# A change to a kernel

A Trainium2 kernel in raw Bass. Each change is traced through the code before it is run; then its result is given, and at the end why.

## The inputs

From the reference program:

~~~python
kernel_name = 'mk_prb_d1_jaxref_r8_f1bb26'
_drawn_inputs = setup_inputs
def setup_inputs(seed: int=0):
    np.random.seed(seed)
    _w = jnp.asarray
    def _L0_attn_setup():
        import jax, jax.numpy as jnp
        import numpy as np
        B, S, DM = (2, 256, 256)
        H, KVH, HD = (16, 4, 128)
        REP = H // KVH
        ROPE_BASE = 10000.0
        EPS = 1e-06
        def _rope_tables(seq_len, dim):
            inv_freq = 1.0 / ROPE_BASE ** (jnp.arange(0, dim, 2, dtype=jnp.float32) / dim)
            t = jnp.arange(seq_len, dtype=jnp.float32)
            freqs = jnp.outer(t, inv_freq)
            emb = jnp.concatenate([freqs, freqs], -1)
            return (jnp.cos(emb), jnp.sin(emb))
        def _rotate_half(x):
            d = x.shape[-1] // 2
            return jnp.concatenate([-x[..., d:], x[..., :d]], axis=-1)
        key = jax.random.key(seed)
        k0, k1, k2, k3, k4 = jax.random.split(key, 5)
        w = lambda k, o, i: jax.random.normal(k, (o, i), jnp.float32) * (1.0 / np.sqrt(i))
        return {'x': jax.random.normal(k0, (B, S, DM), jnp.float32), 'Wq': w(k1, H * HD, DM), 'Wk': w(k2, KVH * HD, DM), 'Wv': w(k3, KVH * HD, DM), 'Wo': w(k4, DM, H * HD)}
    _L0_attn_in = _L0_attn_setup()
    def _L0_ffn_setup():
        import jax, jax.numpy as jnp
        import numpy as np
        D_MODEL = 256
        D_EXPERT = 1024
        EPS = 1e-08
        def ternary_quant(w):
            scale = jnp.mean(jnp.abs(w)) + EPS
            q = jnp.clip(jnp.round(w / scale), -1.0, 1.0) * scale
            return w + jax.lax.stop_gradient(q - w)
        key = jax.random.key(seed)
        k_x, k_up, k_gate, k_down = jax.random.split(key, 4)
        std_in = 1.0 / np.sqrt(D_MODEL)
        std_exp = 1.0 / np.sqrt(D_EXPERT)
        return {'x': jax.random.normal(k_x, (4, 256, D_MODEL), dtype=jnp.float32), 'W_up': jax.random.normal(k_up, (D_EXPERT, D_MODEL), dtype=jnp.float32) * std_in, 'W_gate': jax.random.normal(k_gate, (D_EXPERT, D_MODEL), dtype=jnp.float32) * std_in, 'W_down': jax.random.normal(k_down, (D_MODEL, D_EXPERT), dtype=jnp.float32) * std_exp}
    _L0_ffn_in = _L0_ffn_setup()
    _d = {'L0_attn_x': _L0_attn_in['x'], 'L0_attn_Wq': _L0_attn_in['Wq'], 'L0_attn_Wk': _L0_attn_in['Wk'], 'L0_attn_Wv': _L0_attn_in['Wv'], 'L0_attn_Wo': _L0_attn_in['Wo'], 'L0_ffn_W_up': _L0_ffn_in['W_up'], 'L0_ffn_W_gate': _L0_ffn_in['W_gate'], 'L0_ffn_W_down': _L0_ffn_in['W_down']}
    _x0 = _d['L0_attn_x']
    _d['L0_attn_x'] = jax.random.normal(jax.random.fold_in(jax.random.key(seed), 1), (2, 512, 256), dtype=_x0.dtype)
    del _x0
    return _d
def setup_inputs(seed=0):
    import zlib
    import numpy as np
    out = dict(_drawn_inputs(seed))
    spreads = {}
    factors = {'L0_attn_Wq': 26.54, 'L0_attn_Wk': 20.29}
    for name, (base, spread) in spreads.items():
        noise = np.random.default_rng([zlib.crc32(name.encode()), seed]).standard_normal(out[name].shape)
        drawn = base * np.exp(spread * noise) if base else spread * noise
        out[name] = jnp.asarray(drawn.astype(out[name].dtype))
    for name, factor in factors.items():
        out[name] = (out[name] * factor).astype(out[name].dtype)
    return out
~~~

## The kernel

This version passes the check below. Parts that the changes do not touch are left out, as marked.

~~~python
from contextlib import ExitStack
import concourse.bass as bass
import numpy as np
from concourse import mybir
F32 = mybir.dt.float32
F32R = mybir.dt.float32r
ALU = mybir.AluOpType
ACT = mybir.ActivationFunctionType
P = 128
B, S, DM = 2, 512, 256
H, KVH, HD = 16, 4, 128
REP = H // KVH
FF = 1024
CT = DM // P
NC = S // P
TILES = B * NC
UNITS = TILES * KVH
FT = FF // P
KV = KVH * HD
# ... lines 20 to 23 left out
W_K = 0
W_V = W_K + CT * KV
W_Q = W_V + CT * KV
W_O = W_Q + CT * H * HD
W_ALL = W_O + H * DM
W_CHUNK = CT * KV
W_CHUNKS = W_ALL // W_CHUNK
T_UP, T_GATE, T_DOWN = 0, CT * FF, 2 * CT * FF
T_ALL = 3 * CT * FF
FFN_STEPS = B * FT
# ... lines 34 to 43 stand in the diff
    if c is None:
        if count > 0:
            engine.wait_ge(sem, count + start)
    else:
        assert count + start > 0
        engine.wait_ge(sem, c * per_round + count + start)
def tile_of(slot):
    return slot // KVH
def proj_index(tile, what):
    return 6 * tile + {"k": 0, "v": 1}.get(what, 2 + what if isinstance(what, int) else 0)
# ... lines 54 to 63 stand in the diff
    return 0 <= k < UNITS
def has_state(tile):
    return 0 <= tile < TILES - B
def splits_state(tile):
    return -B <= tile < TILES - B
def build(nc, x, w_attn, w_ffn, consts, out):
    with ExitStack() as ctx:
        def sem(name):
# ... lines 72 to 78 stand in the diff
        used = {"r": 0, "f": 0}
        def take(region, words):
            at = used[region]
            used[region] += words
            return (region_r if region == "r" else region_f)[:, at:at + words]
        w_split = take("r", 2 * W_ALL).rearrange("p (s n) -> p s n", s=2)
        xt_split = take("r", 2 * CT * B * S).rearrange("p (s c t) -> p s c t", s=2, c=CT)
        shared_r = take("r", 20 * KV)
        tern = shared_r[:, 0:T_ALL]
        o_split = shared_r[:, 0:4 * KV].rearrange("p (s r n) -> p s r n", s=2, r=2)
        by_tile = shared_r[:, 4 * KV:].rearrange("p (r w s n) -> p w s r n", r=2, w=4, s=2)[:, :, :, ::-1]
        v_split, kt_split, k_split, state_split = (by_tile[:, i] for i in range(4))
        assert T_ALL == 12 * KV
        qt_split = take("r", 4 * KV).rearrange("p (s r n) -> p s r n", s=2, r=2)
        p_split = take("r", 4 * KV).rearrange("p (s r n) -> p s r n", s=2, r=2)
        hid_split = p_split
        x_stat = take("r", 2 * 2 * CT * P).rearrange("p (r s c t) -> p r s c t", r=2, s=2, c=CT)
# ... lines 96 to 109 stand in the diff
        mask = const_f[:, 2 * NC * HD:2 * NC * HD + P]
        ident = const_f[:, 2 * NC * HD + P:2 * NC * HD + 2 * P]
        ones_f = const_f[:, 2 * NC * HD + 2 * P:2 * NC * HD + 3 * P]
        stats = small[:, 0:6 * TILES].rearrange("p (t n) -> p t n", t=TILES)
        moments = small[:, 48:48 + 2 * TILES].rearrange("p (t n) -> p t n", t=TILES)
        var, root, rstd, newton = (small[:, 64 + 8 * i:72 + 8 * i] for i in range(4))
        abs_sum = small[:, 96:102]
        scale, thresh, neg_thresh = small[:, 102:105], small[:, 105:108], small[:, 108:111]
# ... lines 118 to 120 left out
        bank = ctx.enter_context(nc.psum_tensor("bank", [P, 8, 512], F32))
        ps_total = [bank[:, i, 0:1] for i in (2, 3, 0)]
        ps_xt = [bank[:, i, :] for i in (0, 1, 5, 6)]
        ps_up, ps_gate = bank[:, 2, :], bank[:, 3, :]
        ps_ffn = bank[:, 4:8:3, :].rearrange("p a (h n) -> p a h n", h=2)
        ps_proj, ps_score = bank[:, 0:2, :], bank[:, 2:4, :]
        ps_o, ps_tr, ps_sum, ps_y = bank[:, 4, :], bank[:, 5, :], bank[:, 6, :], bank[:, 7, :]
        x_loaded = [sem(f"x_loaded{b}") for b in range(B)]
# ... lines 129 to 132 left out
        xn_done = [sem(f"xn_done{b}") for b in range(B)]
        abs_done, total_done, tern_step = sem("abs_done"), sem("total_done"), sem("tern_step")
        above = [sem(f"above{w}") for w in range(3)]
        tern_done = [sem(f"tern_done{w}") for w in range(3)]
        xt_done, xt_hi, xt_ready = sem("xt_done"), sem("xt_hi"), sem("xt_ready")
        flags_done = sem("flags_done")
        up_done = sem("up_done")
        gate_done, silu_done, hid_done = sem("gate_done"), sem("silu_done"), sem("hid_done")
        hid_hi, hid_ready, down_done = sem("hid_hi"), sem("hid_ready"), sem("down_done")
        ffn_added, w_hi, w_ready = sem("ffn_added"), sem("w_hi"), sem("w_ready")
        inc_done, inc_read = sem("inc_done"), sem("inc_read")
        x_stat_loaded = [sem(f"x_stat_loaded{r}") for r in range(2)]
        zeroed = sem("zeroed")
        projected, proj_read = sem("projected"), sem("proj_read")
        rotated, clipped, exped = sem("rotated"), sem("clipped"), sem("exped")
# ... lines 148 to 150 left out
        transposed, tr_hi, tr_ready = sem("transposed"), sem("tr_hi"), sem("tr_ready")
        sum_done, sum_read = sem("sum_done"), sem("sum_read")
        scored, masked, p_hi, p_ready = sem("scored"), sem("masked"), sem("p_hi"), sem("p_ready")
        o_done, o_hi, o_copied, o_ready = sem("o_done"), sem("o_hi"), sem("o_copied"), sem("o_ready")
        state_hi, state_ready = sem("state_hi"), sem("state_ready")
        y_done, y_half, out_ready, out_stored = sem("y_done"), sem("y_half"), sem("out_ready"), sem("out_stored")
# ... lines 157 to 162 stand in the diff
            out_v = out.rearrange("b (c p) n -> b p c n", p=P)
            n_const = 2 * NC * HD
            for b in range(B):
                sp.dma_start(acc[:, b * NC:(b + 1) * NC], x_in[b]).then_inc(x_loaded[b], 16)
            sp.dma_start(t_raw[:, T_UP:T_GATE], w_ffn[:, T_UP:T_GATE]).then_inc(t_loaded[0], 16)
            sp.dma_start(const_f[:, n_const:], consts[:, n_const:]).then_inc(ident_loaded, 16)
            sp.dma_start(t_raw[:, T_GATE:T_DOWN], w_ffn[:, T_GATE:T_DOWN]).then_inc(t_loaded[1], 16)
            sp.dma_start(t_raw[:, T_DOWN:], w_ffn[:, T_DOWN:]).then_inc(t_loaded[2], 16)
            sp.dma_start(const_f[:, 0:n_const], consts[:, 0:n_const]).then_inc(consts_loaded, 16)
            sp.wait_ge(xt_done, B * CT)
            for i in range(2):
                sp.dma_start(w_raw[:, i], w_attn[:, i * W_CHUNK:(i + 1) * W_CHUNK]).then_inc(w_loaded[i], 16)
            def load_x_stat(c, tile):
                r = tile % 2
                wait_round(sp, projected, c, 6 * 2, proj_index(tile - 2, 3) + 1)
                chunk = tile // B if c is None else c + tile // B
# ... lines 179 to 181 left out
            def store(c, tile):
                wait_round(sp, out_ready, c, 2, tile + 1, START)
                chunk = tile // B if c is None else c + tile // B
# ... lines 185 to 190 left out
            with sp.Fori(0, W_CHUNKS // 2 - 1) as pair:
                for r in range(2):
                    sp.wait_ge(w_ready, pair * 2 + r + 1)
# ... lines 194 to 201 left out
            sp.wait_ge(out_stored, 16 * TILES)
        @block.tensor
        def _(pe):
            for counter in (sum_done, inc_done, o_done, y_done):
                pe.sem_inc(counter, START)
            def total(w):
                pe.wait_ge(abs_done, 2 * w + 2)
                for i in range(2):
                    mm = nc.tensor.matmul(ps_total[w], ones_f, abs_sum[:, 2 * w + i:2 * w + i + 1],
                                          start=(i == 0), stop=(i == 1))
                mm.then_inc(total_done, 1)
            def transpose_xn(b):
                pe.wait_ge(xn_done[b], NC)
                for half in range(CT):
                    for t in range(NC):
# ... lines 217 to 242 stand in the diff
                    pe.wait_ge(ffn_added, b)
                pe.wait_ge(hid_ready, b * FT + j + 1)
                for lo in range(2):
                    for t in range(NC):
                        mm = nc.tensor.matmul(ps_ffn[:, t // 2, t % 2], hid_split[:, lo, j % 2, t * P:(t + 1) * P],
                                              tern[:, T_DOWN + j * DM:T_DOWN + (j + 1) * DM],
                                              start=(j == 0 and lo == 0 and t % 2 == 0),
                                              stop=(j == FT - 1 and lo == 1), skip_group_check=True)
                mm.then_inc(down_done, 1)
            def project(c, tile, what):
                r = tile % 2
                n = proj_index(tile, what)
                if what == "k":
                    wait_round(pe, x_stat_loaded[r], c, 16, 16 * (tile // 2 + 1))
                wait_round(pe, proj_read, c, 12, n - 1)
                if what in ("k", "v"):
                    col = W_K if what == "k" else W_V
                    chunk = 0 if what == "k" else 1
                else:
                    col, chunk = W_Q + what * CT * KV, 2 + what
                if c is None and tile == 0:
                    pe.wait_ge(w_ready, chunk + 1)
                passes = [(s, w, half) for half in range(CT) for s, w in ((0, 0), (0, 1), (1, 0))]
                for i, (s, w, half) in enumerate(passes):
                    at = col + half * KV
                    mm = nc.tensor.matmul(ps_proj[:, n % 2], x_stat[:, r, s, half],
                                          w_split[:, w, at:at + KV], start=(i == 0), stop=(i == len(passes) - 1))
                mm.then_inc(projected, 1)
            def transpose(c, tile, what):
                if what == "k":
                    wait_round(pe, k_formed, c, 2, tile + 1)
                    src = k_feat
                else:
                    wait_round(pe, normed, c, 8, KVH * tile + what + 1)
                    src = q_feat[:, what % 2]
                n = rope_index(tile, what)
                wait_round(pe, tr_ready, c, 10, n)
                for h in range(REP):
                    mm = nc.tensor.transpose(ps_tr[:, h * P:(h + 1) * P], src[:, h * P:(h + 1) * P], ident)
                mm.then_inc(transposed, 1)
            def slot(c, k):
                tile, g = tile_of(k), k % KVH
                r, kr = tile % 2, k % 2
                if is_unit(k):
                    wait_round(pe, tr_ready, c, 10, rope_index(tile, g) + 1)
                    wait_round(pe, masked, c, 8, k - 1, START)
                    for i, (s, m) in enumerate(((0, 0), (0, 1), (1, 0))):
# ... lines 290 to 307 stand in the diff
                            o_st = o_split[:, s, pr, h * P:(h + 1) * P]
                            if s == 0:
                                mm = nc.tensor.matmul(ps_y.rearrange("p (w n) -> p w n", w=2), o_st,
                                                      w_split[:, :, at:at + DM], start=first, stop=last)
                            else:
                                mm = nc.tensor.matmul(ps_y[:, 0:DM], o_st, w_split[:, 0, at:at + DM],
                                                      start=first, stop=last)
                    mm.then_inc(y_done, 1)
                if (g == 1 and 0 <= tile + 1 < TILES) or (g == 2 and has_state(tile + 1)):
                    new = tile + 1
                    wait_round(pe, k_ready, c, 2, new + 1)
                    wait_round(pe, sum_read, c, 4, 2 * new + g - 1, START)
                    if g == 1:
                        wait_round(pe, inc_read, c, 2, new - 1, START)
                    for s in range(2):
                        mm = nc.tensor.matmul(ps_sum, tri if g == 1 else ones, k_split[:, s, new % 2],
                                              start=(s == 0), stop=(s == 1))
                    mm.then_inc(sum_done, 1)
                if g == 3 and has_state(tile):
                    wait_round(pe, sum_read, c, 4, 2 * tile + 4, START)
                    wait_round(pe, proj_read, c, 12, proj_index(tile, "v") + 1)
                    for j in range(KVH):
                        cols = slice(j * P, (j + 1) * P)
                        for i, (s, m) in enumerate(((0, 0), (0, 1), (1, 0))):
                            mm = nc.tensor.matmul(ps_sum[:, cols], k_split[:, s, r, cols], v_split[:, m, r, cols],
                                                  start=(i == 0), stop=(i == 2))
                    mm.then_inc(inc_done, 1)
                if transposes_k(k):
                    transpose(c, tile + 1, "k")
                if is_unit(k):
# ... lines 338 to 342 left out
                    wait_round(pe, proj_read, c, 12, proj_index(tile, "v") + 1)
                    wait_round(pe, p_hi, c, 8, k + 1)
                    for s in range(2):
                        nc.tensor.matmul(ps_o, v_split[:, s, r, g * P:(g + 1) * P], p_split[:, 0, kr],
                                         start=False, stop=False)
                    wait_round(pe, p_ready, c, 8, k + 1, START)
                    nc.tensor.matmul(ps_o, v_split[:, 0, r, g * P:(g + 1) * P], p_split[:, 1, kr],
                                     start=False, stop=True).then_inc(o_done, 1)
# ... lines 351 to 377 stand in the diff
        @block.vector
        def _(dve):
            v = nc.vector
            for counter in (masked, sum_read, inc_read, out_ready):
                dve.sem_inc(counter, START)
            step = [0]
            def chained(sem, ins):
                step[0] += 1
                ins.then_inc(sem, 1)
                dve.wait_ge(sem, step[0])
            for t in range(TILES):
                if t % NC == 0:
                    dve.wait_ge(x_loaded[t // NC], 16)
                ins = v.bn_stats(stats[:, t], acc[:, t])
            chained(ln_step, ins)
            for t in range(TILES):
                ins = v.bn_aggr(moments[:, t], stats[:, t])
# ... lines 395 to 415 left out
            def ternary(w, half):
                def view(region):
                    if w == 2:
                        at = T_DOWN + half * FF
                        return region[:, at:at + FF]
                    at = (T_UP, T_GATE)[w]
# ... lines 422 to 427 left out
            def split_xt(b):
                for half in range(CT):
                    dve.wait_ge(xt_hi, b * CT + half + 1)
                    dst = xt_split[:, :, half, b * S:(b + 1) * S]
# ... lines 432 to 441 left out
            def ffn_step(step):
                b, j = divmod(step, FT)
                dve.wait_ge(gate_done, step + 1)
                dve.wait_ge(silu_done, step + 1)
                v.scalar_tensor_tensor(hid[:, j % 2], ps_gate, gd_scale, hid[:, j % 2],
                                       ALU.mult, ALU.mult).then_inc(hid_done, 1)
# ... lines 448 to 451 left out
                if step in W_STEP:
                    i = W_STEP[step]
                    cols = slice(i * W_CHUNK, (i + 1) * W_CHUNK)
                    dve.wait_ge(w_hi, i + 1)
                    v.tensor_tensor(w_split[:, 1, cols], w_raw[:, i % 2], w_split[:, 0, cols].bitcast(F32),
                                    ALU.subtract).then_inc(w_ready, 1)
            def add_ffn(b):
                dve.wait_ge(down_done, (b + 1) * FT)
                for i in range(2):
                    half = acc[:, b * NC + 2 * i:b * NC + 2 * i + 2]
# ... lines 462 to 477 stand in the diff
                wait_round(dve, tr_hi, c, 10, w + 1)
                dst = kt_split[:, :, tile % 2] if what == "k" else qt_split[:, :, what % 2]
                v.tensor_tensor(dst[:, 1], ps_tr, dst[:, 0].bitcast(F32), ALU.subtract).then_inc(tr_ready, 1)
            def slot(c, k):
                tile, g = tile_of(k), k % KVH
# ... lines 483 to 496 stand in the diff
                    wait_round(dve, p_ready, c, 8, k - 1, START)
                    v.tensor_tensor(heads(p_mask[:, k % 2]), heads(ps_score[:, k % 2]),
                                    mask.rearrange("p (o n) -> p o n", o=1).broadcast_to([P, REP, P]),
                                    ALU.mult).then_inc(masked, 1)
                if g == 1 and 0 <= new < TILES:
                    wait_round(dve, k_hi, c, 2, new + 1)
                    v.tensor_tensor(k_split[:, 1, new % 2], k_feat, k_split[:, 0, new % 2].bitcast(F32),
                                    ALU.subtract).then_inc(k_ready, 1)
                if is_unit(f):
# ... lines 506 to 518 stand in the diff
                for i, (t, what) in enumerate(projections):
                    if i == 1 and is_unit(k + 1):
                        split_transposed(c, tile_of(k + 1), (k + 1) % KVH)
                    if what == "v":
                        wait_round(dve, v_hi, c, 2, t + 1)
                        v.tensor_tensor(v_split[:, 1, t % 2], ps_proj[:, proj_index(t, what) % 2],
                                        v_split[:, 0, t % 2].bitcast(F32), ALU.subtract).then_inc(proj_read, 1)
                    else:
                        rotate(c, t, what)
                    if i == 0 and is_unit(f):
                        wait_round(dve, den_done, c, 8, f + 1)
                        v.reciprocal(rden[:, fr], den[:, fr]).then_inc(rden_done, 1)
                if not projections and is_unit(f):
                    wait_round(dve, den_done, c, 8, f + 1)
                    v.reciprocal(rden[:, fr], den[:, fr]).then_inc(rden_done, 1)
                if len(projections) == 1 and is_unit(k + 1):
                    split_transposed(c, tile_of(k + 1), (k + 1) % KVH)
# ... lines 536 to 569 stand in the diff
                        dve.wait_ge(consts_loaded, 16)
# ... lines 571 to 579 stand in the diff
        @block.scalar
        def _(act):
            s = nc.scalar
            act.wait_ge(ln_step, 3)
            s.activation(root, var, ACT.Sqrt).then_inc(root_done, 1)
# ... lines 585 to 591 left out
            def xt_hi_of(b):
                for half in range(CT):
                    act.wait_ge(xt_done, b * CT + half + 1)
                    s.activation(xt_split[:, 0, half, b * S:(b + 1) * S], ps_xt[b * CT + half],
                                 ACT.Copy).then_inc(xt_hi, 1)
# ... lines 597 to 601 left out
            s.activation(tri, mask, ACT.Copy).then_inc(flags_done, 1)
# ... lines 603 to 605 left out
            def ffn_step(step):
                b, j = divmod(step, FT)
                act.wait_ge(up_done, step + 1)
                if step >= 2:
                    act.wait_ge(hid_ready, step - 1)
                s.activation(hid[:, j % 2], ps_up, ACT.Silu, scale=up_scale).then_inc(silu_done, 1)
                act.wait_ge(hid_done, step + 1)
                if step >= 2:
                    act.wait_ge(down_done, step - 1)
                s.activation(hid_split[:, 0, j % 2], hid[:, j % 2], ACT.Copy).then_inc(hid_hi, 1)
# ... lines 616 to 620 left out
            def exp(c, tile, what):
                w = rope_index(tile, what)
                wait_round(act, rotated, c, 10, w + 1)
                if what == "k":
                    wait_round(act, transposed, c, 10, rope_index(tile - 1, "k") + 1)
                    wait_round(act, k_ready, c, 2, tile)
                    dst = k_feat
# ... lines 628 to 634 stand in the diff
                wait_round(act, transposed, c, 10, rope_index(tile, what) + 1)
                if what == "k":
                    wait_round(act, o_done, c, 8, KVH * (tile - 1), START)
                    dst = kt_split[:, 0, tile % 2]
                else:
                    wait_round(act, o_done, c, 8, KVH * tile + what - 1, START)
                    dst = qt_split[:, 0, what % 2]
                s.activation(dst, ps_tr, ACT.Copy).then_inc(tr_hi, 1)
            def slot(c, k):
                tile, g = tile_of(k), k % KVH
# ... lines 645 to 651 stand in the diff
                if g == 1 and 0 <= new < TILES:
                    wait_round(act, k_formed, c, 2, new + 1)
                    wait_round(act, inc_done, c, 2, new - 1, START)
                    s.activation(k_split[:, 0, new % 2], k_feat, ACT.Copy).then_inc(k_hi, 1)
                if is_unit(k):
# ... lines 657 to 663 stand in the diff
                                 ).then_inc(v_hi, 1)
                if is_unit(k + 1):
# ... lines 666 to 688 stand in the diff
        @block.gpsimd
        def _(pool):
            p = nc.gpsimd
            for counter in (p_ready, o_ready):
                pool.sem_inc(counter, START)
            pool.wait_ge(ln_step, LN_STEPS)
            for t in range(NC, TILES):
# ... lines 696 to 702 left out
            def slot(c, k):
                tile, g = tile_of(k), k % KVH
                new = tile + 1
                if is_unit(k - 1):
                    r = (k - 1) % 2
                    wait_round(pool, o_copied, c, 8, k)
                    p.tensor_tensor(o_split[:, 1, r], o_copy[:, r], o_split[:, 0, r].bitcast(F32), ALU.subtract
                                    ).then_inc(o_ready, 1)
                if is_unit(k):
# ... lines 712 to 728 stand in the diff
                    if step == min(FILL_STEP):
# ... lines 730 to 740 stand in the diff
def constants():
    inv_freq = (1.0 / np.float32(10000.0) ** (np.arange(0, HD, 2, dtype=np.float32) / np.float32(HD)))
    freqs = np.outer(np.arange(S, dtype=np.float32), inv_freq.astype(np.float32)).astype(np.float32)
    cos = np.concatenate([np.cos(freqs)] * 2, -1).reshape(NC, P, HD).transpose(1, 0, 2).reshape(P, -1)
    sin = np.concatenate([-np.sin(freqs), np.sin(freqs)], -1).reshape(NC, P, HD).transpose(1, 0, 2).reshape(P, -1)
# ... lines 746 to 767 left out
~~~

## The check

Each version is built for the chip and then run in the instruction-level simulator with its race detector on. The run must end, and the outputs must be finite and agree with the reference within bounds. A version can fail by a data race, a semaphore race, a deadlock, NaN or inf, wrong values, a read of memory that it has not written, or a refusal by the build. The simulator fills memory that was never written with NaN and refuses most reads of bytes that still belong to an earlier tile.

## Change 1, to the kernel above

~~~diff
--- before.py
+++ after.py
@@ -34,10 +34,12 @@
 TERN_STEP = {0: [(0, 1)], 1: [(1, 1)], 2: [(2, 1)]}
 XT_STEP = 3
 W_STEP = {3 + i: i for i in range(W_CHUNKS)}
-FILL_STEP = {8: -4, 10: -3, 12: -2, 14: -1}
-assert KVH == len(FILL_STEP)
+FILL_STEP = {6: -5, 8: -4, 10: -3, 12: -2, 14: -1}
+DOWN_LAG = 2
 ROUNDS, PER_ROUND = 3, 2 * KVH
-SLOTS_AFTER = range(ROUNDS * PER_ROUND + 1, UNITS + 1)
+SLOTS_BEFORE = range(0, 2)
+LOOP_SLOTS = range(2, 2 + PER_ROUND)
+SLOTS_AFTER = range(2 + ROUNDS * PER_ROUND, UNITS + 3)
 SCALE_BLOCK = 1.0 / (FF * DM)
 START = 1
 def wait_round(engine, sem, c, per_round, count, start=0):
@@ -54,10 +56,11 @@
 def rope_index(tile, what):
     return 5 * tile + (0 if what == "k" else 1 + what)
 def slot_projections(k):
-    tile, g = tile_of(k), k % KVH
-    order = {0: [(tile, 3), (tile + 1, "k")], 1: [(tile + 1, "v"), (tile + 1, 0)],
-             2: [(tile + 1, 1)], 3: [(tile + 1, 2)]}[g]
+    new, g = tile_of(k) + 1, k % KVH
+    order = {0: [(new, "v"), (new, 0)], 1: [(new, 1)], 2: [(new, 2)], 3: [(new, 3), (new + 1, "k")]}[g]
     return [(t, w) for t, w in order if 0 <= t < TILES]
+def slot_rotations(k):
+    return [(t, w) for t, w in slot_projections(k) if w != "v"]
 def transposes_k(k):
     return k % KVH == 2 and 0 <= tile_of(k) + 1 < TILES
 def is_unit(k):
@@ -72,7 +75,7 @@
             return ctx.enter_context(nc.semaphore(name))
         r_words = 2 * W_ALL + 2 * CT * B * S + 28 * KV + 2 * 2 * CT * P + 2 * P
         f_tmp = T_ALL + 2 * W_CHUNK + 2 * 512
-        f_words = TILES * DM + max(f_tmp, 17 * KV) + 2 * NC * HD + 3 * P
+        f_words = TILES * DM + max(f_tmp, 18 * KV) + 2 * NC * HD + 3 * P
         region_r = ctx.enter_context(nc.sbuf_tensor("region_r", [P, r_words], F32R))
         region_f = ctx.enter_context(nc.sbuf_tensor("region_f", [P, f_words], F32))
         small = ctx.enter_context(nc.sbuf_tensor("small", [P, 160], F32))
@@ -96,14 +99,16 @@
         tri = take("r", P)
         ones = take("r", P)
         acc = take("f", TILES * DM).rearrange("p (t n) -> p t n", t=TILES)
-        shared_f = take("f", max(f_tmp, 17 * KV))
+        shared_f = take("f", max(f_tmp, 18 * KV))
         t_raw = shared_f[:, 0:T_ALL]
         w_raw = shared_f[:, T_ALL:T_ALL + 2 * W_CHUNK].rearrange("p (r n) -> p r n", r=2)
         hid = shared_f[:, T_ALL + 2 * W_CHUNK:f_tmp].rearrange("p (r n) -> p r n", r=2)
         xn = shared_f[:, T_ALL:T_ALL + TILES * DM].rearrange("p (t n) -> p t n", t=TILES)
-        att = shared_f[:, 0:17 * KV].rearrange("p (b n) -> p b n", n=KV)
-        rope_a, rope_b, q_feat, k_total = att[:, 0:2], att[:, 2:4], att[:, 4:6], att[:, 6:8]
-        state, k_feat, z_sum, p_mask, o_copy = att[:, 8:10], att[:, 10], att[:, 11:13], att[:, 13:15], att[:, 15:17]
+        att = shared_f[:, 0:18 * KV].rearrange("p (b n) -> p b n", n=KV)
+        rope_q, rope_k, rope_b = att[:, 0:2], att[:, 2], att[:, 3:5]
+        q_feat, k_feat, k_total = att[:, 5:7], att[:, 7], att[:, 8:10]
+        z_sum, state = [att[:, 10], att[:, 12]], [att[:, 11], att[:, 13]]
+        p_mask, o_copy = att[:, 14:16], att[:, 16:18]
         const_f = take("f", 2 * NC * HD + 3 * P)
         cos_t = const_f[:, 0:NC * HD].rearrange("p (c n) -> p c n", c=NC)
         sin_t = const_f[:, NC * HD:2 * NC * HD].rearrange("p (c n) -> p c n", c=NC)
@@ -157,6 +162,10 @@
         block = ctx.enter_context(nc.Block())
         def heads(ap):
             return ap.rearrange("p (h n) -> p h n", h=REP)
+        def rope_a(what):
+            return rope_k if what == "k" else rope_q[:, what % 2]
+        def rope_b_place(what):
+            return 0 if what == "k" else what % 2
         @block.sync
         def _(sp):
             x_in = x.rearrange("b (c p) n -> b p c n", p=P)
@@ -217,26 +226,29 @@
                         mm = nc.tensor.transpose(ps_xt[CT * b + half][:, t * P:(t + 1) * P],
                                                  xn[:, NC * b + t, half * P:(half + 1) * P], ident)
                     mm.then_inc(xt_done, 1)
-            def up(b, j):
-                step = b * FT + j
-                if b == 0 and j % (FT // 2) == 0:
-                    pe.wait_ge(tern_done[0], j // (FT // 2) + 1)
-                pe.wait_ge(xt_ready, CT * (b + 1))
-                for ps, at in ((ps_up, T_UP), (ps_gate, T_GATE)):
-                    if at == T_UP and step:
-                        pe.wait_ge(silu_done, step)
-                    if at == T_GATE:
-                        if step:
-                            pe.wait_ge(hid_done, step)
-                        if b == 0 and j % (FT // 2) == 0:
-                            pe.wait_ge(tern_done[1], j // (FT // 2) + 1)
-                    for half in range(CT):
-                        col = at + half * FF + j * P
-                        for lo in range(2):
-                            mm = nc.tensor.matmul(ps, tern[:, col:col + P], xt_split[:, lo, half, b * S:(b + 1) * S],
-                                                  start=(half == 0 and lo == 0), stop=(half == CT - 1 and lo == 1))
-                    mm.then_inc(up_done if at == T_UP else gate_done, 1)
-            def down(b, j):
+            def hidden(step, ps, at):
+                b, j = divmod(step, FT)
+                for half in range(CT):
+                    col = at + half * FF + j * P
+                    for lo in range(2):
+                        mm = nc.tensor.matmul(ps, tern[:, col:col + P], xt_split[:, lo, half, b * S:(b + 1) * S],
+                                              start=(half == 0 and lo == 0), stop=(half == CT - 1 and lo == 1))
+                return mm
+            def up(step):
+                if step < FT:
+                    pe.wait_ge(tern_done[0], step // (FT // 2) + 1)
+                pe.wait_ge(xt_ready, CT * (step // FT + 1))
+                if step:
+                    pe.wait_ge(silu_done, step)
+                hidden(step, ps_up, T_UP).then_inc(up_done, 1)
+            def gate(step):
+                if step < FT:
+                    pe.wait_ge(tern_done[1], step // (FT // 2) + 1)
+                if step:
+                    pe.wait_ge(hid_done, step)
+                hidden(step, ps_gate, T_GATE).then_inc(gate_done, 1)
+            def down(step):
+                b, j = divmod(step, FT)
                 if b == 0 and j % (FT // 2) == 0:
                     pe.wait_ge(tern_done[2], j // (FT // 2) + 1)
                 if j == 0 and b:
@@ -290,18 +302,22 @@
                         mm = nc.tensor.matmul(ps_score[:, kr], kt_split[:, s, r, g * P:(g + 1) * P],
                                               qt_split[:, m, kr], start=(i == 0), stop=(i == 2))
                     mm.then_inc(scored, 1)
-                for t, what in slot_projections(k):
+                projections = slot_projections(k)
+                for t, what in projections[:1]:
                     project(c, t, what)
                 if is_unit(k + 1):
                     transpose(c, tile_of(k + 1), (k + 1) % KVH)
-                if is_unit(k - 1):
-                    wait_round(pe, o_hi, c, 8, k)
-                    tw, gw, pr = tile_of(k - 1), (k - 1) % KVH, (k - 1) % 2
+                for t, what in projections[1:]:
+                    project(c, t, what)
+                e = k - 2
+                if is_unit(e):
+                    wait_round(pe, o_hi, c, 8, e + 1)
+                    tw, gw, pr = tile_of(e), e % KVH, e % 2
                     if gw == 0:
                         wait_round(pe, out_ready, c, 2, tw, START)
                     for s in range(2):
                         if s == 1:
-                            wait_round(pe, o_ready, c, 8, k, START)
+                            wait_round(pe, o_ready, c, 8, e + 1, START)
                         for h in range(REP):
                             at = W_O + (gw * REP + h) * DM
                             first, last = gw == 0 and s == 0 and h == 0, gw == KVH - 1 and s == 1 and h == REP - 1
@@ -351,27 +367,28 @@
             pe.wait_ge(ident_loaded, 16)
             total(0)
             transpose_xn(0)
-            total(1)
-            transpose_xn(1)
             for step in range(FFN_STEPS):
-                b, j = divmod(step, FT)
-                up(b, j)
+                up(step)
                 if step == 0:
-                    pe.wait_ge(xt_ready, CT)
+                    total(1)
                     total(2)
-                else:
-                    down(*divmod(step - 1, FT))
+                    transpose_xn(1)
+                gate(step)
+                if step >= DOWN_LAG:
+                    down(step - DOWN_LAG)
                 if step in FILL_STEP:
                     if step == min(FILL_STEP):
                         pe.wait_ge(tern_step, 1 + 3 * 2)
                         pe.wait_ge(flags_done, 2)
                     slot(None, FILL_STEP[step])
-            down(B - 1, FT - 1)
+            for step in range(FFN_STEPS - DOWN_LAG, FFN_STEPS):
+                down(step)
             pe.wait_ge(w_ready, W_CHUNKS)
             pe.wait_ge(ffn_added, B)
-            slot(None, 0)
+            for k in SLOTS_BEFORE:
+                slot(None, k)
             with pe.Fori(0, ROUNDS) as c:
-                for k in range(1, PER_ROUND + 1):
+                for k in LOOP_SLOTS:
                     slot(c, k)
             for k in SLOTS_AFTER:
                 slot(None, k)
@@ -462,16 +479,15 @@
                     ins = v.tensor_tensor(half, ps_ffn[:, i], half, ALU.add)
                 ins.then_inc(ffn_added, 1)
             def rotate(c, tile, what):
-                n, w = proj_index(tile, what), rope_index(tile, what)
+                n = proj_index(tile, what)
                 chunk = tile // B if c is None else c + tile // B
                 wait_round(dve, projected, c, 12, n + 1)
-                prev = (tile, what)
                 src = ps_proj[:, n % 2]
-                v.tensor_tensor(heads(rope_a[:, w % 2]), heads(src),
+                v.tensor_tensor(heads(rope_a(what)), heads(src),
                                 cos_t[:, bass.ds(chunk, 1), :].broadcast_to([P, REP, HD]), ALU.mult)
                 swapped = src.rearrange("p (h u e) -> p h u e", h=REP, u=2)[:, :, ::-1, :]
                 sin = sin_t[:, bass.ds(chunk, 1), :].rearrange("p o (u e) -> p o u e", u=2)
-                v.tensor_tensor(rope_b[:, w % 2].rearrange("p (h u e) -> p h u e", h=REP, u=2), swapped,
+                v.tensor_tensor(rope_b[:, rope_b_place(what)].rearrange("p (h u e) -> p h u e", h=REP, u=2), swapped,
                                 sin.broadcast_to([P, REP, 2, HD // 2]), ALU.mult).then_inc(proj_read, 1)
             def split_transposed(c, tile, what):
                 w = rope_index(tile, what)
@@ -483,14 +499,13 @@
                 new = tile + 1
                 if g == 1 and 0 <= new < TILES:
                     wait_round(dve, exped, c, 10, rope_index(new, "k") + 1)
-                    v.scalar_tensor_tensor(k_feat, rope_a[:, rope_index(new, "k") % 2], 1.0, k_feat,
+                    v.scalar_tensor_tensor(k_feat, rope_k, 1.0, k_feat,
                                            ALU.add, ALU.max).then_inc(k_formed, 1)
                 f = k + 2
                 if is_unit(f):
                     ft, fg, fr = tile_of(f), f % KVH, f % 2
-                    w = rope_index(ft, fg)
-                    wait_round(dve, exped, c, 10, w + 1)
-                    v.scalar_tensor_tensor(q_feat[:, fr], rope_a[:, w % 2], 1.0, q_feat[:, fr],
+                    wait_round(dve, exped, c, 10, rope_index(ft, fg) + 1)
+                    v.scalar_tensor_tensor(q_feat[:, fr], rope_q[:, fr], 1.0, q_feat[:, fr],
                                            ALU.add, ALU.max).then_inc(q_formed, 1)
                 if is_unit(k):
                     wait_round(dve, scored, c, 8, k + 1)
@@ -506,13 +521,23 @@
                     wait_round(dve, q_formed, c, 8, f + 1)
                     wait_round(dve, sum_read, c, 4, 2 * ft + 1, START)
                     wait_round(dve, normed, c, 8, f - 1)
+                    wait_round(dve, rotated, c, 10, rope_index(*divmod(min(f + 1, UNITS - 1), KVH)) + 1)
                     for h in range(REP):
                         cols = slice(h * P, (h + 1) * P)
-                        ins = v.tensor_tensor_reduce(out=rope_b[:, w % 2, cols], in0=q_feat[:, fr, cols],
-                                                     in1=z_sum[:, ft % 2, fg * P:(fg + 1) * P], scale=1.0,
+                        ins = v.tensor_tensor_reduce(out=rope_b[:, (fr + 1) % 2, cols], in0=q_feat[:, fr, cols],
+                                                     in1=z_sum[ft % 2][:, fg * P:(fg + 1) * P], scale=1.0,
                                                      scalar=DEN_EPS, op0=ALU.mult, op1=ALU.add,
                                                      accum_out=den[:, fr, h:h + 1])
                     ins.then_inc(den_done, 1)
+                if g == 2 and 0 <= tile - 1 < TILES:
+                    old = tile - 1
+                    wait_round(dve, y_done, c, 8, KVH * old + KVH, START)
+                    chunk = old // B if c is None else c + old // B
+                    dst = acc[:, bass.ds(chunk + (old % B) * NC, 1), :]
+                    y = ps_y.rearrange("p (w n) -> p w n", w=2)
+                    v.tensor_tensor(dst, y[:, 0:1], dst, ALU.add).then_inc(y_half, 1)
+                    wait_round(dve, y_half, c, 2, old + 1)
+                    v.tensor_tensor(dst, y[:, 1:2], dst, ALU.add).then_inc(out_ready, 1)
                 projections = slot_projections(k)
                 if not projections and is_unit(k + 1):
                     split_transposed(c, tile_of(k + 1), (k + 1) % KVH)
@@ -536,34 +561,25 @@
                 if g == 1 and 0 <= new < TILES:
                     wait_round(dve, sum_done, c, 4, 2 * new + 1, START)
                     wait_round(dve, sum_read, c, 4, 2 * new - 2, START)
-                    v.tensor_tensor(z_sum[:, new % 2], ps_sum, k_total[:, new % 2], ALU.add).then_inc(sum_read, 1)
+                    v.tensor_tensor(z_sum[new % 2], ps_sum, k_total[:, new % 2], ALU.add).then_inc(sum_read, 1)
                 if g == 2 and has_state(new):
                     wait_round(dve, sum_done, c, 4, 2 * new + 2, START)
                     v.tensor_tensor(k_total[:, new % 2], ps_sum, k_total[:, new % 2], ALU.add
                                     ).then_inc(sum_read, 1)
                 if transposes_k(k):
                     split_transposed(c, new, "k")
-                if g == 3 and splits_state(tile - 1):
+                if g == 0 and splits_state(tile - 1):
                     old = tile - 1
                     wait_round(dve, state_hi, c, 2, old + B + 1)
-                    v.tensor_tensor(state_split[:, 1, old % 2], state[:, old % 2],
+                    v.tensor_tensor(state_split[:, 1, old % 2], state[old % 2],
                                     state_split[:, 0, old % 2].bitcast(F32), ALU.subtract).then_inc(state_ready, 1)
                 if g == 3 and has_state(tile):
                     wait_round(dve, inc_done, c, 2, tile + 1, START)
                     wait_round(dve, state_ready, c, 2, tile + 1)
-                    v.tensor_tensor(state[:, tile % 2], ps_sum, state[:, tile % 2], ALU.add).then_inc(inc_read, 1)
-                if g == 0 and 0 <= tile - 1 < TILES:
-                    old = tile - 1
-                    wait_round(dve, y_done, c, 8, KVH * old + KVH, START)
-                    chunk = old // B if c is None else c + old // B
-                    dst = acc[:, bass.ds(chunk + (old % B) * NC, 1), :]
-                    y = ps_y.rearrange("p (w n) -> p w n", w=2)
-                    v.tensor_tensor(dst, y[:, 0:1], dst, ALU.add).then_inc(y_half, 1)
-                    wait_round(dve, y_half, c, 2, old + 1)
-                    v.tensor_tensor(dst, y[:, 1:2], dst, ALU.add).then_inc(out_ready, 1)
+                    v.tensor_tensor(state[tile % 2], ps_sum, state[tile % 2], ALU.add).then_inc(inc_read, 1)
             for step in range(FFN_STEPS):
                 ffn_step(step)
-                if step % FT == 0 and step:
+                if step % FT == DOWN_LAG - 1 and step > FT:
                     add_ffn(step // FT - 1)
                 if step in FILL_STEP:
                     if step == min(FILL_STEP):
@@ -571,9 +587,11 @@
                         dve.wait_ge(zeroed, 2)
                     slot(None, FILL_STEP[step])
             add_ffn(B - 1)
-            slot(None, 0)
+            dve.wait_ge(zeroed, 3)
+            for k in SLOTS_BEFORE:
+                slot(None, k)
             with dve.Fori(0, ROUNDS) as c:
-                for k in range(1, PER_ROUND + 1):
+                for k in LOOP_SLOTS:
                     slot(c, k)
             for k in SLOTS_AFTER:
                 slot(None, k)
@@ -628,7 +646,7 @@
                 else:
                     wait_round(act, transposed, c, 10, rope_index(*divmod(KVH * tile + what - 2, KVH)) + 1)
                     dst = q_feat[:, what % 2]
-                s.activation(dst, rope_a[:, w % 2], ACT.Relu, scale=-1.0).then_inc(clipped, 1)
+                s.activation(dst, rope_a(what), ACT.Relu, scale=-1.0).then_inc(clipped, 1)
                 wait_round(act, clipped, c, 10, w + 1)
                 s.activation(dst, dst, ACT.Exp, scale=-1.0).then_inc(exped, 1)
             def split_transposed(c, tile, what):
@@ -645,7 +663,7 @@
                 new = tile + 1
                 if is_unit(k - 1):
                     wait_round(act, o_done, c, 8, k, START)
-                    wait_round(act, y_done, c, 8, k - 1, START)
+                    wait_round(act, y_done, c, 8, k - 2, START)
                     s.activation(o_split[:, 0, (k - 1) % 2], ps_o, ACT.Copy).then_inc(o_hi, 1)
                     wait_round(act, o_ready, c, 8, k - 1, START)
                     s.activation(o_copy[:, (k - 1) % 2], ps_o, ACT.Copy).then_inc(o_copied, 1)
@@ -657,7 +675,7 @@
                     wait_round(act, masked, c, 8, k + 1, START)
                     wait_round(act, o_done, c, 8, k - 1, START)
                     s.activation(p_split[:, 0, k % 2], p_mask[:, k % 2], ACT.Copy).then_inc(p_hi, 1)
-                if g == 1 and 0 <= new < TILES:
+                if g == 0 and 0 <= new < TILES:
                     wait_round(act, projected, c, 12, proj_index(new, "v") + 1)
                     wait_round(act, o_done, c, 8, KVH * (new - 1), START)
                     s.activation(v_split[:, 0, new % 2], ps_proj[:, proj_index(new, "v") % 2], ACT.Copy
@@ -666,23 +684,23 @@
                     split_transposed(c, tile_of(k + 1), (k + 1) % KVH)
                 if transposes_k(k):
                     split_transposed(c, new, "k")
-                for t, what in slot_projections(k):
-                    if what != "v":
-                        exp(c, t, what)
-                if g == 2 and splits_state(tile - 1):
+                for t, what in slot_rotations(k - 1):
+                    exp(c, t, what)
+                if g == 0 and splits_state(tile - 1):
                     old = tile - 1
                     if old < 0 and c is None:
-                        act.wait_ge(zeroed, 2)
+                        act.wait_ge(zeroed, old + B + 2)
                     wait_round(act, inc_read, c, 2, old + 1, START)
                     wait_round(act, o_done, c, 8, KVH * (old + 1), START)
-                    s.activation(state_split[:, 0, old % 2], state[:, old % 2], ACT.Copy).then_inc(state_hi, 1)
+                    s.activation(state_split[:, 0, old % 2], state[old % 2], ACT.Copy).then_inc(state_hi, 1)
             for step in range(FFN_STEPS):
                 ffn_step(step)
                 if step in FILL_STEP:
                     slot(None, FILL_STEP[step])
-            slot(None, 0)
+            for k in SLOTS_BEFORE:
+                slot(None, k)
             with act.Fori(0, ROUNDS) as c:
-                for k in range(1, PER_ROUND + 1):
+                for k in LOOP_SLOTS:
                     slot(c, k)
             for k in SLOTS_AFTER:
                 slot(None, k)
@@ -712,17 +730,16 @@
                     wait_round(pool, p_hi, c, 8, k + 1)
                     p.tensor_tensor(p_split[:, 1, k % 2], p_mask[:, k % 2], p_split[:, 0, k % 2].bitcast(F32),
                                     ALU.subtract).then_inc(p_ready, 1)
-                for t, what in slot_projections(k):
-                    if what != "v":
-                        w = rope_index(t, what) % 2
-                        wait_round(pool, proj_read, c, 12, proj_index(t, what) + 1)
-                        p.tensor_tensor(rope_a[:, w], rope_a[:, w], rope_b[:, w], ALU.add).then_inc(rotated, 1)
                 f = k + 2
                 if is_unit(f):
                     wait_round(pool, rden_done, c, 8, f + 1)
                     d = rden[:, f % 2].rearrange("p (h o) -> p h o", o=1).broadcast_to([P, REP, P])
                     p.tensor_tensor(heads(q_feat[:, f % 2]), heads(q_feat[:, f % 2]), d, ALU.mult
                                     ).then_inc(normed, 1)
+                for t, what in slot_rotations(k):
+                    wait_round(pool, proj_read, c, 12, proj_index(t, what) + 1)
+                    p.tensor_tensor(rope_a(what), rope_a(what), rope_b[:, rope_b_place(what)], ALU.add
+                                    ).then_inc(rotated, 1)
             for step in range(FFN_STEPS):
                 ffn_step(step)
                 if step in FILL_STEP:
@@ -730,11 +747,14 @@
                         for w in range(3):
                             pool.wait_ge(tern_done[w], 2)
                         p.memset(k_total, 0.0).then_inc(zeroed, 1)
-                        p.memset(state, 0.0).then_inc(zeroed, 1)
+                        p.memset(state[0], 0.0).then_inc(zeroed, 1)
                     slot(None, FILL_STEP[step])
-            slot(None, 0)
+            pool.wait_ge(w_ready, W_CHUNKS)
+            p.memset(state[1], 0.0).then_inc(zeroed, 1)
+            for k in SLOTS_BEFORE:
+                slot(None, k)
             with pool.Fori(0, ROUNDS) as c:
-                for k in range(1, PER_ROUND + 1):
+                for k in LOOP_SLOTS:
                     slot(c, k)
             for k in SLOTS_AFTER:
                 slot(None, k)
~~~

### Trace

1. The diff, hunk by hunk.
- Schedule constants: `FILL_STEP` gains `6: -5`. `DOWN_LAG = 2`. The loop covers slots 2..9 instead of 1..8, and the tail runs from 26 to UNITS+2 = 34.
- `slot_projections` shifts one slot earlier. `slot_rotations` is new.
- `shared_f` becomes 18*KV. `rope_a` splits into `rope_q[2]` and `rope_k`; `rope_b` stays two blocks; `z_sum` and `state` become lists.
- `rope_a(what)` and `rope_b_place(what)` are new.
- PE: `up`/`gate`/`down` are split, totals are reordered, and y moves to e = k-2.
- DVE: `rotate`, den scratch and a `rotated` wait; output add moves from g==0 to g==2; state split moves to g==0; `add_ffn` at step 9.
- ACT: v at g==0, exps use rotations of k-1, state split at g==0.
- Pool: rotations move behind `normed`; `state[1]` is zeroed late.

2. Space. f_tmp = 6144 + 2048 + 1024 = 9216 = 18*512, so `max(f_tmp, 18 * KV)` equals the old maximum and nothing grows. Blocks 0..11 lie on `t_raw`, 12..15 on `w_raw`, 16..17 on `hid`.

3. Does `state[1]` (block 13) get zeroed while weights still pass through `w_raw`? Pool executes `pool.wait_ge(w_ready, W_CHUNKS)` first, with 10 chunks. DVE waits `zeroed` 3 before slot 0, and ACT waits old+B+2 = 3 at old = -1. At slot -4 (old = -2) ACT waits 2, which is `state[0]`. These places are ordered.

4. Does `state_split[0, 1]` at slot 0 overwrite `tern` while a down step reads it? ACT's slot 0 first waits `masked`, which needs `scored` of slot 0, issued by PE behind all downs. The write is safe.

5. FFN banks. `up(0)` waits `xt_ready` 2 before `total(2)` reuses bank 0, and `gate(0)` waits `tern_done[1]` before overwriting bank 3. DVE's initial order of ternary and `split_xt` calls is left out, so whether it needs `total(1)` before `xt_ready` cannot be seen. With lag 2, ACT at step s waits `down_done` s-1, given by `down(s-2)`, which PE issues behind `gate(s)`. For s = 9, `down(7)` completes the eighth increment; DVE's `add_ffn(0)` at step 9 precedes `down(8)`, which waits `ffn_added` 1. This closes.

6. Projection order. Slot -5 gives (0,k), n = 0; slot -4 gives (0,v),(0,0), n = 1, 2; slot -1 gives (0,3),(1,k), n = 5, 6; slot 0 gives n = 7, 8. The order is monotone, and banks 0/1 alternate under `proj_read` n-1.

7. Who orders reuse of `rope_b`? DVE writes `rope_b[:, rope_b_place(what)]` in `rotate`, and Pool reads it in the add that increments `rotated`. `rotate` waits only `projected`. Place 0 carries k, q0 and q2. At g==3, k follows q2: den waits `rotated` for unit k+3 = (new,2), so that reuse is ordered. At g==0, (new,0) follows (new,k), which Pool reads in the preceding slot, as its last instruction there.

8. Run slot 4 (tile 1, new 2). Den has f = 6, f+1 = 7, so it waits `rotated` rope_index(1,3)+1 = 10, plus the round base. The add of (2,k) has index 10 and needs 11. Does another wait cover it? `q_formed` waits `exped` 9. `v_hi` comes from ACT before ACT's `exp(c, 2, "k")`. `tr_hi` of unit 5 goes back to `normed` of unit 5, and Pool now issues `normed` before its rotations. The `exped` wait for k comes at g==1, one slot later. None covers it.

9. The earliest instance is slot -4, at FFN step 8. DVE wrote `rope_b[0]` for (0,k) at step 6, and Pool's add reads it there. DVE then does v, then `rotate(0,0)`, writing `rope_b[0]`. Den and `split_transposed` are inactive (f = -2, k+1 = -3). PE's project waits only `proj_read` and `w_ready`, and `v_hi` precedes ACT's exp of (0,k). The visible FFN waits reach `hid_ready` 7 (`silu(8)`, `down(6)`), which step 6's FFN work gives. Lines 448-451 and Pool's FFN lines are left out; on the printed lines nothing orders Pool's read before DVE's write. The Trainium skill's architecture page says the engines run in parallel and synchronize only through semaphores, so distance in time is not an order. Slot 0 happens to be covered by `zeroed` 3; slot 4 is not. This is a write-after-read race.

10. Output add. The block now asks `g == 2 and 0 <= tile - 1 < TILES`. Within the loop, k is the Python value 2..9. k = 6 gives old = 0. k = 2 gives tile 0, old = -1, so no code is emitted for k = 2 in any round. Yet k = 2 stands for slots 10 and 18, whose old tiles are 1 and 3. The former g==0 placement hit k = 4 and 8, old 0 and 1, both emitted.

11. Follow the count. `out_ready` starts at 1. Round 0, k = 6 makes it 2. In round 1 PE at k = 2 has e = 0, gw = 0, tw = 0 and waits c*2 + 0 + 1 = 3. DVE emits no add there; its next, at k = 6 of round 1, waits `y_done` 8+4+1 = 13, which needs y matmuls behind PE's stuck wait. No other printed line increments `out_ready`. This is a certain hang, in round 1.

12. Other loop-edge conditions. State splits at k = 4, 8 give old 0, 1 and reach 4, 5 at c = 2. Sums at k = 6, c = 2 run for tile 6, as the count 14 for tile 7 expects. State increments at k = 3, 7 end at tile 5. These agree.

13. New operands: Pool touches only SBUF, and DVE's output adds take one PSUM input each. No rule is broken.

14. Weighing. Two faults stand. The hang is independent of timing but arrives only at slot 10. The unordered reuse of `rope_b[0]` is present on every schedule as a missing order, and is met at slot -4, during the FFN, long before. The race detector should therefore report first; if it lets that pair through, the run hangs on `out_ready`. The forecast is failure, by a data race on `rope_b`, with deadlock as the close alternative.

Verdict before the run: it fails with a data race (chance of passing: 3 in 100).

### Result

The version failed with a data race.

~~~text
RaceCondition: Single-core race (core 0)
WRITE(region_f) without proper synchronization with prior op READ(region_f) which is Pool instruction #19, but this WRITE is only synchronized with Pool instructions through #18.
Prior Instruction I-2683 :  PL TensorTensor wait:S[proj_read]>=1 out=[dt.float32@region_f_set+3072:[[12672, 128], [1, 512]]] in=[dt.float32@region_f_set+3072:[[12672, 128], [1, 512]], dt.float32@region_f_set+3584:[[12672, 128], [1, 512]]] op=AluOpType.add  update:S[rotated]++1
Current Instruction I-1552 : DVE TensorTensor out=[dt.float32@region_f_set+3584:[[12672, 128], [1, 512]]] in=[dt.float32@bank_set+64:[[4096, 128], [128, 4], [-64, 2], [1, 64]], dt.float32@region_f_set+11776:[[12672, 128], [0, 4], [1, 128]]] op=AluOpType.mult  update:S[proj_read]++1
~~~

## Trying a fix

Step 9 found it: region_f+3584 is `rope_b[:, 0]`; Pool #19 (I-2683) reads it for (0,k), and I-1552 writes it for (0,0), synchronized only through Pool #18. `rotate` needs Pool's `rotated` count. Steps 10 and 11 found the hidden hang; `out_ready` needs a loop-periodic place.

~~~diff
--- before.py
+++ after.py
@@ -486,4 +486,6 @@
                 v.tensor_tensor(heads(rope_a(what)), heads(src),
                                 cos_t[:, bass.ds(chunk, 1), :].broadcast_to([P, REP, HD]), ALU.mult)
+                if what == 0:
+                    wait_round(dve, rotated, c, 10, rope_index(tile, "k") + 1)
                 swapped = src.rearrange("p (h u e) -> p h u e", h=REP, u=2)[:, :, ::-1, :]
                 sin = sin_t[:, bass.ds(chunk, 1), :].rearrange("p o (u e) -> p o u e", u=2)
@@ -530,5 +532,5 @@
                                                      accum_out=den[:, fr, h:h + 1])
                     ins.then_inc(den_done, 1)
-                if g == 2 and 0 <= tile - 1 < TILES:
+                if g == 1 and 0 <= tile - 1 < TILES:
                     old = tile - 1
                     wait_round(dve, y_done, c, 8, KVH * old + KVH, START)
~~~

Pool's add for k now precedes the q0 write; the other reuses of `rope_b` follow the den wait. At g == 1 the output adds fall on k = 5 and 9, old 0 and 1 in every round, and slots 29 and 33 finish tiles 6 and 7. The y they need uses `o_ready` of the preceding slot, so no cycle appears. The DVE waits earlier on `y_done`; left-out lines, the SP order above all, remain the main risk. Chance of passing: 82 in 100.

The patched version passed the check.

The run confirms that both hunks build and pass together, with no report; neither was tried alone, the hang was never run, and the patched version was not run on a chip. The patch cures the fault. It gives up the overlap of Pool's "k" add with the sine multiply of query projection 0 (`what == 0`, four heads), and the change's g == 2 place for the output add. Slot 34 in `SLOTS_AFTER` now emits nothing and could go.

## Why change 1 failed

The deciding rule is that of the Trainium skill's architecture page: engines run in parallel, and only semaphores order them. Before the change the place was `w % 2`, and w = 0 and 1 here, so the two consecutive rotations used different blocks. The result on a chip could be wrong: an early write would put the query's sine product into the key's sum. No chip was run.

The trace in hindsight. The forecast was right. Step 9 decided it, naming the exact pair; step 7 found the shared place.

Step 9 leaned on unprinted FFN lines; "only synchronized with Pool instructions through #18" settles that they give no order to this read. The left-out order doubted in step 5 did not stop the patched version.

The hang in steps 10 and 11 recounts correctly from the printed lines: `k = 2` has old -1, so round 1 would wait for `out_ready` 3 with 2 reached. The failing run stopped at the race, so the hang was not run. The patched version lacks its cause: at g == 1 the loop's adds fall at `k = 5` and 9, both emitted.

To carry over. When scratch indexed by a running parity is re-indexed by role, list consecutive users of each block and find the wait between one engine's read and the next engine's write. When a block moves to another slot of a partly peeled loop, check that what its compile-time condition gives at the loop's first-trip indices is right for every trip.
